# A change to a kernel

A Trainium2 kernel in raw Bass. Each change is traced through the code before it is run; then its result is given, and at the end why.

## The inputs

From the reference program:

~~~python
kernel_name = 'mk_cond_seq_d1_seqx_r4_61c717'
~~~

The reference program's inputs, by name, type and shape:

~~~text
x: float32 [128, 64, 256]
cond_2048: float32 [128, 512]
mask_BxSx1_fk1: float32 [128, 64, 1]
L0_cond_ln_w: float32 [256]
L0_cond_ln_b: float32 [256]
L0_cond_Wq: float32 [256, 256]
L0_cond_bq: float32 [256]
L0_cond_Wk: float32 [256, 256]
L0_cond_bk: float32 [256]
L0_cond_Wv: float32 [256, 256]
L0_cond_bv: float32 [256]
L0_cond_W_emb: float32 [512, 512]
L0_cond_b_emb: float32 [512]
L0_cond_ln2_w: float32 [256]
L0_cond_ln2_b: float32 [256]
L0_cond_W_out: float32 [256, 256]
L0_cond_b_out: float32 [256]
~~~

## The kernel

This version passes the check below. Parts that the changes do not touch are left out, as marked.

~~~python
import numpy as np
import concourse.bass as bass
from concourse import mybir
from contextlib import ExitStack
def build_layer(nc, x, cond_t, columns_in, b_qvk, mask_rows, wq, wk, wv, w_emb, w_out, b_out, out):
    fp32 = mybir.dt.float32
    f32r = mybir.dt.float32r
    ALU = mybir.AluOpType
    ACT = mybir.ActivationFunctionType
    AX = mybir.AxisListType
    P = 128
    ROWS, D = x.shape
    BATCH, SEQ = mask_rows.shape
    HEADS = 8
    DH = D // HEADS
# ... lines 16 to 23 stand in the diff
    AW = DH + 1
    EPS = 1e-5
    ctx = ExitStack()
    with ctx:
        def sb(name, shape, dt=fp32):
# ... lines 29 to 35 stand in the diff
        w_k_lo = sb("w_k_lo", [P, C, D], f32r)
        w_o_hi = sb("w_o_hi", [P, C, D], f32r)
        w_o_lo = sb("w_o_lo", [P, C, D], f32r)
        bo_all = sb("bo_all", [P, D])
        ident = sb("ident", [P, P])
# ... lines 41 to 47 stand in the diff
        lnw, lnb, ln2w, ln2b = (small[:, n * C:n * C + C] for n in range(4))
        b_e = small[:, 4 * C:6 * C]
        mask_c = small[:, 6 * C:]
        emb = sb("emb", [P, 2 * C, BATCH])
        brow = sb("brow", [1, 3 * D])
# ... lines 53 to 60 stand in the diff
        xhat = sb("xhat", [P, 2, T, D])
        xt_hi = sb("xt_hi", [P, C, GT], f32r)
        xt_lo = sb("xt_lo", [P, C, GT], f32r)
        kmax = sb("kmax", [P, C, GB])
        k_t = sb("k_t", [P, 2, C, GT])
        qmax = sb("qmax", [P, T, HEADS])
        q_s = sb("q_s", [P, 2, T, D])
        v_s = sb("v_s", [P, 2, T, HEADS, AW])
        e_k = sb("e_k", [P, T, D])
        kv = sb("kv", [P, GB, C, AW])
        rk = sb("rk", [P, 2, GB // 2, C])
        q_t = sb("q_t", [P, C, GT])
        rq = sb("rq", [P, T * C, HC])
        y_s = sb("y_s", [P, T, D])
        ystat = sb("ystat", [P, T, 6])
        ymv = sb("ymv", [P, T, 2])
        yr = sb("yr", [P, 4, T])
        z_s = sb("z_s", [P, C, GT])
        th = sb("th", [P, C, GT])
        h_s = sb("h_s", [P, C, GT])
        h_hi = sb("h_hi", [P, C, GT], f32r)
        h_lo = sb("h_lo", [P, C, GT], f32r)
        w_qv = q_t
        w_o = y_s[:, 0:C, :]
        w_k = y_s[:, C:2 * C, :]
        w_e = [z_s, h_s]
        cond = th[:, 0, :].rearrange("p (c b) -> p c b", c=EC)
        tanh_c = th[:, 1, :].rearrange("p (c b) -> p c b", c=EC)
        def bank(name):
            return ctx.enter_context(nc.psum_tensor(name, [P, 512], fp32))
        by = ctx.enter_context(nc.psum_tensor("by", [P, HC, 512], fp32))
        be = [by[:, 0, :], by[:, 1, :]]
        bt = [by[:, 2, :], by[:, 3, :]]
        bk_ = [bank("bk0"), bank("bk1")]
# ... lines 95 to 98 left out
        mask_in = sem("mask_in")
# ... lines 100 to 106 left out
        pick_d = sem("pick_d")
        sel_d = sem("sel_d")
        x_in = [sem("x_in0"), sem("x_in1")]
        stored = sem("stored")
# ... lines 111 to 118 left out
        n_ready = sem("n_ready")
# ... lines 120 to 122 left out
        xstat_d = sem("xstat_d")
        xmv_d = sem("xmv_d")
        xr_d = sem("xr_d")
        xhat_d = sem("xhat_d")
        xt_d = sem("xt_d")
        hi_d = sem("hi_d")
        lo_d = sem("lo_d")
        k_d = sem("k_d")
        kmax_d = sem("kmax_d")
        ksub_d = sem("ksub_d")
        kexp_d = sem("kexp_d")
        qv_d = sem("qv_d")
        v_d = sem("v_d")
        qmax_d = sem("qmax_d")
        qsub_d = sem("qsub_d")
        qexp_d = sem("qexp_d")
        ekt_d = sem("ekt_d")
        ek_d = sem("ek_d")
        att_d = sem("att_d")
        rk_d = sem("rk_d")
        kv_d = sem("kv_d")
        eqt_d = sem("eqt_d")
        qt_d = sem("qt_d")
        y_d = sem("y_d")
        rq_d = sem("rq_d")
        ys_d = sem("ys_d")
        ystat_d = sem("ystat_d")
        ymv_d = sem("ymv_d")
        yve_d = sem("yve_d")
        yr_d = sem("yr_d")
        yhat_d = sem("yhat_d")
# ... lines 154 to 156 left out
        th_d = sem("th_d")
        h_d = sem("h_d")
        hhi_d = sem("hhi_d")
        hlo_d = sem("hlo_d")
        xb_d = sem("xb_d")
        o_d = sem("o_d")
        res_d = sem("res_d")
        block = ctx.enter_context(nc.Block())
        def wait(eng, s, n):
            if isinstance(n, int) and n <= 0:
                return
            eng.wait_ge(s, n)
        def wait_apart(eng, s, n):
            wait(eng, s, n)
            if not isinstance(n, int):
                eng.nop(nofuse=True)
        def steps(eng, body, after_first=None):
            def at(i):
                body(i, i % 2, i + 1 < G, 0 <= i < G, 0 <= i - 1 < G, 0 <= i - 2 < G)
            at(-1)
            if after_first:
# ... lines 178 to 209 stand in the diff
            sp.dma_start(w_qv[:, :, D:2 * D], wv.rearrange("(c p) n -> p c n", p=P)).then_inc(wqv_in, 16)
            sp.dma_start(w_o, w_out.rearrange("(c p) n -> p c n", p=P)).then_inc(wo_in, 16)
# ... lines 212 to 233 stand in the diff
            pool.memset(neg_half[:, :], -0.5).then_inc(pool_init, 1)
            pool.wait_ge(id_zero, 1)
            pool.affine_select(out=ident[:, :], in_=ident[:, :], compare_op=ALU.not_equal, fill=1.0, base=0,
                               pattern=[[-1, P]], channel_multiplier=1).then_inc(pool_init, 1)
# ... lines 238 to 250 stand in the diff
                    if isinstance(g, int) and g == 0:
                        pool.wait_ge(mod_ready, C)
                    for c in range(C):
                        wait(pool, zs_d, 2 * g + c + 1)
                        shift(nc.gpsimd, g, c).then_inc(z_d, 1)
                if N:
# ... lines 257 to 303 stand in the diff
                              .rearrange("(c p) n -> p c n", p=P)).then_inc(we_in, 16)
# ... lines 305 to 352 stand in the diff
                        for j in range(2 * C):
                            nc.scalar.activation(emb[:, j, :], be[1][:, j * BATCH:(j + 1) * BATCH], ACT.Identity,
                                                 scale=0.5, bias=b_e[:, j:j + 1]).then_inc(emb_out, 1)
                    v_tile(i, par, 0)
                    v_tile(i, par, 1)
                if O:
# ... lines 359 to 382 stand in the diff
            steps(act, body)
        @block.vector
        def _(dve):
            done = [0]
            def link(ins):
                done[0] += 1
                ins.then_inc(setup_v, 1)
                dve.wait_ge(setup_v, done[0])
            def x_stats(g, parity):
# ... lines 392 to 402 stand in the diff
                link(nc.vector.tensor_tensor(lnb, lnb, lnw, ALU.subtract))
                link(nc.vector.memset(fold[:, :, :], 1.0))
                for c in range(C):
# ... lines 406 to 417 stand in the diff
                nc.vector.tensor_tensor(lo[:, :, :], w, hi[:, :, :].bitcast(fp32),
                                        ALU.subtract).then_inc(weights_ready, 1)
            def weights_k():
                dve.wait_ge(wk_in, 16)
                dve.wait_ge(beta_done, 1)
                for c in range(C):
                    last = nc.vector.scalar_tensor_tensor(w_k[:, c, :], w_k[:, c, :], lnw[:, c:c + 1],
                                                          bk_[0][:, 0:D], ALU.mult, ALU.add)
                link(last)
                split(w_k, w_k_hi, w_k_lo)
                dve.wait_ge(tanh_c_ready, 1)
                nc.vector.scalar_tensor_tensor(tanh_c[:, :, :], tanh_c[:, :, :], 1.0, cond[:, :, :],
                                               ALU.add, ALU.mult).then_inc(silu_c_ready, 1)
            def weights_qv():
                dve.wait_ge(wqv_in, 32)
                dve.wait_ge(beta_done, 2)
                for c in range(C):
                    last = nc.vector.scalar_tensor_tensor(w_qv[:, c, :], w_qv[:, c, :], lnw[:, c:c + 1],
                                                          bv_[0][:, :], ALU.mult, ALU.add)
                link(last)
                split(w_qv[:, :, :], w_qv_hi, w_qv_lo)
            def weights_o():
                dve.wait_ge(wo_in, 16)
                link(nc.vector.tensor_scalar(w_o, w_o, 0.5, None, ALU.mult))
                split(w_o, w_o_hi, w_o_lo)
            def modulation():
                dve.wait_ge(emb_out, 2 * C)
                link(nc.vector.tensor_scalar(emb[:, 0:C, :], emb[:, 0:C, :], 1.0, None, ALU.add))
                for c in range(C):
                    nc.vector.tensor_scalar(mod_scale[:, c, :], emb[:, c, :], ln2w[:, c:c + 1], None,
                                            ALU.mult)
                    nc.vector.scalar_tensor_tensor(mod_shift[:, c, :], emb[:, c, :], ln2b[:, c:c + 1],
                                                   emb[:, C + c, :], ALU.mult, ALU.add).then_inc(mod_ready, 1)
            def weights_k_o():
                weights_k()
                weights_o()
# ... lines 454 to 486 stand in the diff
                for c in range(C):
# ... lines 488 to 500 stand in the diff
                if N:
                    x_stats(i + 1, 1 - par)
                if B:
# ... lines 504 to 571 stand in the diff
        @block.tensor
        def _(pe):
            def mm(dst, lhsT, rhs, start, stop):
                return nc.tensor.matmul(dst, lhsT, rhs, start=start, stop=stop)
            def beta(dst, w, b0, n):
                for c in range(C):
                    mm(dst[:, 0:n], fold[:, c, :], w[:, c, :], c == 0, False)
                mm(dst[:, 0:n], inv_row[:, :], brow[:, b0:b0 + n], False, True).then_inc(beta_done, 1)
# ... lines 580 to 583 left out
            beta(bk_[0], w_k, 2 * D, D)
            pe.wait_ge(wqv_in, 32)
            beta(bv_[0], w_qv, 0, 2 * D)
            def emb_products():
                pe.wait_ge(silu_c_ready, 1)
                pe.wait_ge(we_in, 32)
                for j in range(2 * C):
                    for c in range(EC):
                        last = mm(be[1][:, j * BATCH:(j + 1) * BATCH], w_e[c // 2][:, c % 2, j * P:(j + 1) * P],
                                  tanh_c[:, c, :], c == 0, c == EC - 1)
# ... lines 594 to 601 stand in the diff
                parts = [(xt_hi, w_qv_hi), (xt_hi, w_qv_lo), (xt_lo, w_qv_hi)]
                for n, (a, w) in enumerate(parts):
                    for c in range(C):
                        last = mm(bqv[t][:, :], a[:, c, tok], w[:, c, :], n + c == 0,
                                  n == len(parts) - 1 and c == C - 1)
                last.then_inc(qv_d, 1)
            def exp_k_transposed(g, par):
                if isinstance(g, int) and g == 0:
# ... lines 610 to 628 stand in the diff
            def body(i, par, N, F, B, O):
# ... lines 630 to 638 stand in the diff
                if B:
                    exp_k_transposed(i - 1, par)
# ... lines 641 to 678 stand in the diff
                            col = (t * C + c) * AW
                            for h in range(HC):
                                ch = c * P + h * DH
                                last = mm(be[e][h * DH:h * DH + DH, col:col + AW], e_k[rows, t, ch:ch + DH],
                                          v_s[rows, 1 - par, t, c * HC + h, :], True, True)
                    last.then_inc(att_d, 1)
                if F:
                    if isinstance(i, int) and i == 0:
                        emb_products()
                        pe.wait_ge(weights_ready, 3)
                    qv_tile(i, 0)
                    qv_tile(i, 1)
                if B:
# ... lines 692 to 698 stand in the diff
                            for h in range(HC):
                                rows = slice(h * DH, h * DH + DH)
                                last = mm(by[e * SEQ:e * SEQ + SEQ, h, col:col + AW],
# ... lines 702 to 716 stand in the diff
                            for c in range(C):
                                mm(dst, h_hi[:, c, tok], w_o_hi[:, c, :], c == 0, False)
                                mm(dst, h_hi[:, c, tok], w_o_lo[:, c, :], False, False)
                            if t == 0:
                                wait(pe, hlo_d, 2 * g + 2)
                            for c in range(C):
                                last = mm(dst, h_lo[:, c, tok], w_o_hi[:, c, :], False, c == C - 1)
                        last.then_inc(o_d, 1)
            steps(pe, body)
_ARGS = ["x", "cond_t", "columns_in", "b_qvk", "mask_rows", "wq", "wk", "wv", "w_emb", "w_out", "b_out"]
def kernel(x, cond_2048, mask_BxSx1_fk1, L0_cond_ln_w, L0_cond_ln_b, L0_cond_Wq, L0_cond_bq, L0_cond_Wk, L0_cond_bk,
# ... lines 728 to 732 left out
    P = 128
    def columns(v):
        return np.ascontiguousarray(np.asarray(v).reshape(-1, P).T)
    mask = np.asarray(mask_BxSx1_fk1)
    vectors = [L0_cond_ln_w, L0_cond_ln_b, L0_cond_ln2_w, L0_cond_ln2_b, L0_cond_b_emb, mask.reshape(-1)]
    arrays = [np.asarray(x).reshape(b * s, d), np.ascontiguousarray(np.asarray(cond_2048).T),
              np.concatenate([columns(v) for v in vectors], axis=1),
# ... lines 740 to 751 left out
~~~

## The check

Each version is built for the chip and then run in the instruction-level simulator with its race detector on. The run must end, and the outputs must be finite and agree with the reference within bounds. A version can fail by a data race, a semaphore race, a deadlock, NaN or inf, wrong values, a read of memory that it has not written, or a refusal by the build. The simulator fills memory that was never written with NaN and refuses most reads of bytes that still belong to an earlier tile. The race detector takes semaphore waits and drains, with what follows from them, as order. Queue order serves between TensorE's matmuls and transposes, except in the row-tile case below; on another engine it does not order a compute instruction's write after an earlier compute instruction's read, whatever the distance. It also counts as data races, when nothing orders them, two engines on one PSUM bank and 32-partition quadrant, reads included; two matmuls from different row tiles of one tiling mode into one bank and quadrant; and two Pool instructions in which different Q7 cores both read or both write the same 16 partitions, the cores being counted from each operand's start partition. A wait on an engine's compute instruction covers its earlier compute instructions. Most reads of SBUF or PSUM bytes last written under another tensor's name are refused, padding included.

## Change 1, to the kernel above

~~~diff
--- before.py
+++ after.py
@@ -16,8 +16,11 @@
     C = D // P
     HC = HEADS // C
     GT = 512
-    G = ROWS // GT
     T = GT // P
+    TILES = [4] * 15 + [2, 2]
+    G = len(TILES)
+    R = ROWS // GT
+    LOOP = 5
     GB = GT // SEQ
     E = cond_t.shape[0]
     EC = E // P
@@ -29,7 +32,7 @@
             return ctx.enter_context(nc.sbuf_tensor(name, shape, dt))
         def sem(name):
             return ctx.enter_context(nc.semaphore(name))
-        x_all = sb("x_all", [P, G, T * D])
+        x_all = sb("x_all", [P, ROWS // P, D])
         w_qv_hi = sb("w_qv_hi", [P, C, 2 * D], f32r)
         w_qv_lo = sb("w_qv_lo", [P, C, 2 * D], f32r)
         w_k_hi = sb("w_k_hi", [P, C, D], f32r)
@@ -41,7 +44,7 @@
         mod_scale = sb("mod_scale", [P, C, BATCH])
         mod_shift = sb("mod_shift", [P, C, BATCH])
         n_all = sb("n_all", [P, GT], f32r)
-        pick = sb("pick", [P, G])
+        pick = sb("pick", [P, R])
         sel = sb("sel", [P, 2, P], f32r)
         neg_half = sb("neg_half", [P, T])
         small = sb("small", [P, 6 * C + ROWS // P])
@@ -53,8 +56,8 @@
         fold = sb("fold", [P, C, P])
         inv_row = sb("inv_row", [1, P])
         mask_r = sb("mask_r", [P, GT])
-        n_hi = n_all[0:G, :]
-        n_lo = n_all[32:32 + G, :]
+        n_hi = n_all[0:R, :]
+        n_lo = n_all[32:32 + R, :]
         xstat = sb("xstat", [P, T, 6])
         xmv = sb("xmv", [P, T, 2])
         xr = sb("xr", [P, 4, T])
@@ -178,32 +181,45 @@
                 after_first()
             for i in (0, 1, 2):
                 at(i)
-            with eng.Fori(1, G // 2 - 1) as turn:
+            with eng.Fori(1, LOOP + 1) as turn:
                 body(2 * turn + 1, 1, True, True, True, True)
                 body(2 * turn + 2, 0, True, True, True, True)
-            for i in range(G - 1, G + 2):
+            for i in range(2 * LOOP + 3, G + 2):
                 at(i)
         def last_step(i):
             return isinstance(i, int) and i == G + 1
         def last_y(i):
             return isinstance(i, int) and i == G
         def shift(eng, g, c):
-            z = z_s[:, c, :].rearrange("p (b s) -> p b s", s=SEQ)
-            return eng.tensor_tensor(z, z, mod_shift[:, c, span(g, GB)].unsqueeze(2).broadcast_to([P, GB, SEQ]),
+            n = size(g) * P
+            z = z_s[:, c, 0:n].rearrange("p (b s) -> p b s", s=SEQ)
+            return eng.tensor_tensor(z, z, mod_shift[:, c, batches(g)].unsqueeze(2).broadcast_to([P, n // SEQ, SEQ]),
                                      ALU.add)
-        def h_low(eng, c):
-            return eng.tensor_tensor(h_lo[:, c, :], h_s[:, c, :], h_hi[:, c, :].bitcast(fp32), ALU.subtract)
-        x_h = x.rearrange("(g t p) d -> g p t d", t=T, p=P)
-        o_h = out.rearrange("(g t p) d -> g p t d", t=T, p=P)
-        def group_of(tensor, g):
-            return tensor[:, g:g + 1, :] if isinstance(g, int) else tensor[:, bass.ds(g, 1), :]
-        def span(g, n):
-            return slice(g * n, g * n + n) if isinstance(g, int) else bass.ds(g * n, n)
+        def h_low(eng, g, c):
+            n = size(g) * P
+            return eng.tensor_tensor(h_lo[:, c, 0:n], h_s[:, c, 0:n], h_hi[:, c, 0:n].bitcast(fp32), ALU.subtract)
+        x_h = x.rearrange("(n p) d -> p n d", p=P)
+        o_h = out.rearrange("(n p) d -> p n d", p=P)
+        def tile0(g):
+            return sum(TILES[0:g]) if isinstance(g, int) else g * T
+        def pairs(g):
+            return tile0(g) // 2 if isinstance(g, int) else g * 2
+        def size(g):
+            return TILES[g] if isinstance(g, int) else T
+        def cut(first, n):
+            return slice(first, first + n) if isinstance(first, int) else bass.ds(first, n)
+        def x_of(g):
+            return x_all[:, cut(tile0(g), size(g)), :]
+        def x_tile(g, t):
+            return x_all[:, cut(tile0(g) + t, 1), :].rearrange("p n d -> p (n d)")
+        def batches(g):
+            return cut(tile0(g) * 2, size(g) * 2)
+        def last_pair(g, e):
+            return pairs(g) + (min(e, size(g) // 2 - 1) if isinstance(g, int) else e) + 1
         @block.sync
         def _(sp):
             def load_x(g, parity):
-                sp.dma_start(group_of(x_all, g).rearrange("p g (t d) -> p (g t) d", t=T),
-                             x_h[span(g, 1)].rearrange("g p t d -> p (g t) d")).then_inc(x_in[parity], 16)
+                sp.dma_start(x_of(g), x_h[:, cut(tile0(g), size(g)), :]).then_inc(x_in[parity], 16)
             sp.dma_start(w_k, wk.rearrange("(c p) n -> p c n", p=P)).then_inc(wk_in, 16)
             load_x(0, 0)
             sp.dma_start(w_qv[:, :, 0:D], wq.rearrange("(c p) n -> p c n", p=P)).then_inc(wqv_in, 16)
@@ -212,22 +228,21 @@
             load_x(1, 1)
             sp.dma_start(bo_all[:, :], b_out[None, :].broadcast_to([P, D])).then_inc(bo_in, 16)
             def store(g):
-                wait(sp, res_d, 2 * g + 2)
-                sp.dma_start(o_h[span(g, 1)].rearrange("g p t d -> p (g t) d"),
-                             group_of(x_all, g).rearrange("p g (t d) -> p (g t) d", t=T)).then_inc(stored, 16)
+                wait(sp, res_d, pairs(g + 1))
+                sp.dma_start(o_h[:, cut(tile0(g), size(g)), :], x_of(g)).then_inc(stored, 16)
             def body(i, par, N, F, B, O):
                 if N and not (isinstance(i, int) and i < 1):
-                    wait(sp, xstat_d, 4 * i)
+                    wait(sp, xstat_d, tile0(i))
                     load_x(i + 1, 1 - par)
                 if O and not (isinstance(i, int) and i < 3):
                     store(i - 3)
             steps(sp, body)
-            for e in range(2):
-                sp.wait_ge(res_d, 2 * (G - 1) + e + 1)
-                sp.dma_start(o_h[G - 1][:, 2 * e:2 * e + 2, :],
-                             x_all[:, G - 1, 2 * e * D:(2 * e + 2) * D].rearrange("p (t d) -> p t d", d=D)
-                             ).then_inc(stored, 16)
-            sp.wait_ge(stored, 16 * (G + 1))
+            last = tile0(G - 1)
+            for e in range(size(G - 1) // 2):
+                sp.wait_ge(res_d, pairs(G - 1) + e + 1)
+                sp.dma_start(o_h[:, last + 2 * e:last + 2 * e + 2, :],
+                             x_all[:, last + 2 * e:last + 2 * e + 2, :]).then_inc(stored, 16)
+            sp.wait_ge(stored, 16 * (G - 1 + size(G - 1) // 2))
         @block.gpsimd
         def _(pool):
             pool.memset(ident[:, :], 0.0).then_inc(id_zero, 1)
@@ -238,13 +253,13 @@
             pool.memset(inv_row[:, :], 1.0 / D).then_inc(pool_init, 1)
             pool.memset(n_all[:, :].bitcast(fp32), 0.0).then_inc(n_zero, 1)
             pool.wait_ge(pool_init, 2)
-            nc.gpsimd.tensor_tensor(pick[:, :], ident[:, 0:G], ident[:, 32:32 + G], ALU.add).then_inc(pick_d, 1)
+            nc.gpsimd.tensor_tensor(pick[:, :], ident[:, 0:R], ident[:, 32:32 + R], ALU.add).then_inc(pick_d, 1)
             pool.wait_ge(pick_d, 1)
             pool.memset(v_s[:, :, :, :, DH:AW], 1.0).then_inc(pool_init, 1)
             def select(g, parity):
                 wait(pool, k_d, 2 * g - 2)
                 nc.gpsimd.tensor_copy(sel[:, parity, :],
-                                      pick[:, span(g, 1)].broadcast_to([P, P])).then_inc(sel_d, 1)
+                                      pick[:, cut(tile0(g) // T if isinstance(g, int) else g, 1)].broadcast_to([P, P])).then_inc(sel_d, 1)
             def body(i, par, N, F, B, O):
                 if O and not last_step(i):
                     g = i - 2
@@ -257,47 +272,49 @@
                     g = i + 1
                     if isinstance(g, int) and g == 0:
                         pool.wait_ge(pool_init, 1)
-                    wait(pool, xhat_d, 4 * g)
-                    wait_apart(pool, xmv_d, 4 * g + 4)
-                    nc.gpsimd.tensor_scalar(xr[:, 0, :], xmv[:, :, 1], 1.0, EPS, ALU.mult, ALU.add).then_inc(xr_d, 1)
+                    wait(pool, xhat_d, tile0(g))
+                    wait_apart(pool, xmv_d, tile0(g + 1))
+                    n = size(g)
+                    nc.gpsimd.tensor_scalar(xr[:, 0, 0:n], xmv[:, 0:n, 1], 1.0, EPS, ALU.mult, ALU.add).then_inc(xr_d, 1)
                     wait(pool, xr_d, 4 * g + 1)
-                    nc.gpsimd.tensor_tensor(xr[:, 1, :], xr[:, 0, :], neg_half[:, :], ALU.pow).then_inc(xr_d, 1)
+                    nc.gpsimd.tensor_tensor(xr[:, 1, 0:n], xr[:, 0, 0:n], neg_half[:, 0:n], ALU.pow).then_inc(xr_d, 1)
                     wait(pool, xr_d, 4 * g + 2)
-                    nc.gpsimd.tensor_tensor(xr[:, 2, :], xmv[:, :, 0], xr[:, 1, :], ALU.mult).then_inc(xr_d, 1)
+                    nc.gpsimd.tensor_tensor(xr[:, 2, 0:n], xmv[:, 0:n, 0], xr[:, 1, 0:n], ALU.mult).then_inc(xr_d, 1)
                     wait_apart(pool, xr_d, 4 * g + 3)
-                    nc.gpsimd.tensor_scalar(xr[:, 3, :], xr[:, 2, :], -1.0, 1.0, ALU.mult, ALU.add).then_inc(xr_d, 1)
+                    nc.gpsimd.tensor_scalar(xr[:, 3, 0:n], xr[:, 2, 0:n], -1.0, 1.0, ALU.mult, ALU.add).then_inc(xr_d, 1)
                     select(g, 1 - par)
                 if O and not last_step(i):
                     g = i - 2
                     for c in range(C):
                         wait(pool, hhi_d, 2 * g + c + 1)
-                        wait(pool, o_d, 2 * g)
-                        h_low(nc.gpsimd, c).then_inc(hlo_d, 1)
-                if B:
-                    g = i - 1
-                    wait(pool, yhat_d, 4 * g)
+                        wait(pool, o_d, pairs(g))
+                        h_low(nc.gpsimd, g, c).then_inc(hlo_d, 1)
+                if B:
+                    g = i - 1
+                    n = size(g)
+                    wait(pool, yhat_d, tile0(g))
                     wait(pool, yve_d, 2 * g + 2)
-                    nc.gpsimd.tensor_tensor(yr[:, 1, :], yr[:, 0, :], neg_half[:, :], ALU.pow).then_inc(yr_d, 1)
+                    nc.gpsimd.tensor_tensor(yr[:, 1, 0:n], yr[:, 0, 0:n], neg_half[:, 0:n], ALU.pow).then_inc(yr_d, 1)
                     wait(pool, yr_d, 2 * g + 1)
-                    nc.gpsimd.tensor_tensor(yr[:, 3, :], yr[:, 2, :], yr[:, 1, :], ALU.mult).then_inc(yr_d, 1)
+                    nc.gpsimd.tensor_tensor(yr[:, 3, 0:n], yr[:, 2, 0:n], yr[:, 1, 0:n], ALU.mult).then_inc(yr_d, 1)
                     wait_apart(pool, yr_d, 2 * g + 2)
-                    for t in range(T) if not last_y(i) else (0, 1):
+                    for t in range(n // 2 if last_y(i) else n):
                         nc.gpsimd.tensor_scalar(y_s[:, t, :], y_s[:, t, :], yr[:, 1, t:t + 1], yr[:, 3, t:t + 1],
                                                 ALU.mult, ALU.add).then_inc(yhat_d, 1)
                 if F:
                     g = i
                     if isinstance(g, int) and g == 0:
                         pool.wait_ge(bo_in, 16)
-                    wait(pool, xhat_d, 4 * g + 4)
-                    xg = group_of(x_all, g).rearrange("p g (t d) -> p (g t) d", t=T)
-                    nc.gpsimd.tensor_tensor(xg, xg, bo_all[:, :].unsqueeze(1).broadcast_to([P, T, D]),
+                    wait(pool, xhat_d, tile0(g + 1))
+                    nc.gpsimd.tensor_tensor(x_of(g), x_of(g),
+                                            bo_all[:, :].unsqueeze(1).broadcast_to([P, size(g), D]),
                                             ALU.add).then_inc(xb_d, 1)
             steps(pool, body)
         @block.scalar
         def _(act):
             act.dma_start(small[:, :], columns_in).then_inc(small_in, 16)
             act.dma_start(brow[:, :], b_qvk[None, :]).then_inc(brow_in, 16)
-            act.dma_start(mask_r[0:G, :], mask_rows.rearrange("(g b) s -> g (b s)", b=GB)).then_inc(mask_in, 16)
+            act.dma_start(mask_r[0:R, :], mask_rows.rearrange("(g b) s -> g (b s)", b=GB)).then_inc(mask_in, 16)
             act.dma_start(cond[:, :, :], cond_t.rearrange("(c p) b -> p c b", p=P)).then_inc(cond_in, 16)
             for n in range(2):
                 act.dma_start(w_e[n][:, :, :], w_emb[n * 2 * P:(n + 1) * 2 * P, :]
@@ -305,48 +322,48 @@
             act.wait_ge(cond_in, 16)
             nc.scalar.activation(tanh_c[:, :, :], cond[:, :, :], ACT.Tanh, scale=0.5).then_inc(tanh_c_ready, 1)
             def v_tile(i, par, t):
-                wait(act, qv_d, 4 * i + t + 1)
+                wait(act, qv_d, tile0(i) + t + 1)
                 if t == 0:
                     wait(act, att_d, i - 1)
                 nc.scalar.activation(v_s[:, par, t, :, 0:DH],
                                      bqv[t][:, D:2 * D].rearrange("p (h d) -> p h d", d=DH), ACT.Copy,
-                                     scale=mask_c[:, i * T + t:i * T + t + 1] if isinstance(i, int)
-                                     else mask_c[:, bass.ds(i * T + t, 1)]).then_inc(v_d, 1)
+                                     scale=mask_c[:, cut(tile0(i) + t, 1)]).then_inc(v_d, 1)
             def body(i, par, N, F, B, O):
                 if F:
                     for c in range(C):
                         wait(act, xt_d, 2 * i + c + 1)
-                        wait(act, qv_d, 4 * i)
-                        nc.scalar.activation(xt_hi[:, c, :], bt[c][:, :], ACT.Copy).then_inc(hi_d, 1)
-                if B:
-                    g = i - 1
-                    for e in range(2):
-                        wait(act, ekt_d, 2 * g + e + 1)
+                        wait(act, qv_d, tile0(i))
+                        nc.scalar.activation(xt_hi[:, c, 0:size(i) * P], bt[c][:, 0:size(i) * P], ACT.Copy).then_inc(hi_d, 1)
+                if B:
+                    g = i - 1
+                    for e in range(size(g) // 2):
+                        wait(act, ekt_d, pairs(g) + e + 1)
                         wait(act, att_d, g)
                         nc.scalar.activation(e_k[:, 2 * e:2 * e + 2, :].rearrange("p t d -> p (t d)"), be[e][:, :],
                                              ACT.Copy).then_inc(ek_d, 1)
                 if B:
                     g = i - 1
-                    for e in range(2):
-                        wait(act, qsub_d, 4 * g + 2 * e + 2)
+                    for e in range(size(g) // 2):
+                        wait(act, qsub_d, tile0(g) + 2 * e + 2)
                         q2 = q_s[:, 1 - par, 2 * e:2 * e + 2, :].rearrange("p t d -> p (t d)")
                         nc.scalar.activation(q2, q2, ACT.Exp).then_inc(qexp_d, 1)
                 if F:
                     for c in range(C):
                         wait(act, ksub_d, 2 * i + c + 1)
-                        nc.scalar.activation(k_t[:, par, c, :], k_t[:, par, c, :], ACT.Exp).then_inc(kexp_d, 1)
+                        kk = k_t[:, par, c, 0:size(i) * P]
+                        nc.scalar.activation(kk, kk, ACT.Exp).then_inc(kexp_d, 1)
                 if B:
                     g = i - 1
                     wait(act, y_d, g)
                     for c in range(C):
                         wait(act, eqt_d, 2 * g + c + 1)
-                        nc.scalar.activation(q_t[:, c, :], bt[c][:, :], ACT.Copy).then_inc(qt_d, 1)
+                        nc.scalar.activation(q_t[:, c, 0:size(g) * P], bt[c][:, 0:size(g) * P], ACT.Copy).then_inc(qt_d, 1)
                 if O:
                     g = i - 2
                     for c in range(C):
                         wait(act, z_d, 2 * g + c + 1)
                         wait(act, h_d, 2 * g)
-                        nc.scalar.activation(th[:, c, :], z_s[:, c, :], ACT.Tanh, scale=0.5).then_inc(th_d, 1)
+                        nc.scalar.activation(th[:, c, 0:size(g) * P], z_s[:, c, 0:size(g) * P], ACT.Tanh, scale=0.5).then_inc(th_d, 1)
                 if F:
                     if isinstance(i, int) and i == 0:
                         act.wait_ge(emb_done, 1)
@@ -359,24 +376,23 @@
                     g = i - 2
                     for c in range(C):
                         wait(act, h_d, 2 * g + c + 1)
-                        wait(act, o_d, 2 * g)
-                        nc.scalar.activation(h_hi[:, c, :], h_s[:, c, :], ACT.Copy).then_inc(hhi_d, 1)
+                        wait(act, o_d, pairs(g))
+                        nc.scalar.activation(h_hi[:, c, 0:size(g) * P], h_s[:, c, 0:size(g) * P], ACT.Copy).then_inc(hhi_d, 1)
                 if N:
                     g = i + 1
                     wait(act, xr_d, 4 * g + 4)
                     wait(act, xt_d, 2 * g - 2)
-                    for t in range(T):
+                    for t in range(size(g)):
                         nc.scalar.activation(xhat[:, 1 - par, t, :],
-                                             group_of(x_all, g)[:, :, t * D:t * D + D].rearrange("p g n -> p (g n)"),
-                                             ACT.Identity, scale=xr[:, 1, t:t + 1],
+                                             x_tile(g, t), ACT.Identity, scale=xr[:, 1, t:t + 1],
                                              bias=xr[:, 3, t:t + 1]).then_inc(xhat_d, 1)
                 if F:
-                    v_tile(i, par, 2)
-                    v_tile(i, par, 3)
+                    for t in range(2, size(i)):
+                        v_tile(i, par, t)
                 if B and last_y(i):
                     g = i - 1
                     wait(act, yr_d, 2 * g + 2)
-                    for t in (2, 3):
+                    for t in range(size(g) // 2, size(g)):
                         nc.scalar.activation(y_s[:, t, :], y_s[:, t, :], ACT.Identity, scale=yr[:, 1, t:t + 1],
                                              bias=yr[:, 3, t:t + 1]).then_inc(yhat_d, 1)
             act.wait_ge(small_in, 16)
@@ -392,11 +408,10 @@
                 first = isinstance(g, int)
                 wait(dve, x_in[parity], 16 * (g // 2 + 1) if first else 8 * (g - parity) + 16)
                 wait(dve, xr_d, 4 * g)
-                for t in range(T):
-                    nc.vector.bn_stats(xstat[:, t, :], group_of(x_all, g)[:, :, t * D:t * D + D]
-                                       .rearrange("p g n -> p (g n)")).then_inc(xstat_d, 1)
-                for t in range(T):
-                    wait_apart(dve, xstat_d, 4 * g + t + 1)
+                for t in range(size(g)):
+                    nc.vector.bn_stats(xstat[:, t, :], x_tile(g, t)).then_inc(xstat_d, 1)
+                for t in range(size(g)):
+                    wait_apart(dve, xstat_d, tile0(g) + t + 1)
                     nc.vector.bn_aggr(xmv[:, t, :], xstat[:, t, :]).then_inc(xmv_d, 1)
             def fold_and_mask():
                 dve.wait_ge(small_in, 16)
@@ -406,12 +421,12 @@
                     nc.vector.tensor_scalar(fold[:, c, :], fold[:, c, :], lnb[:, c:c + 1], 1.0 / D,
                                             ALU.mult, ALU.mult).then_inc(fold_ready, 1)
                 dve.wait_ge(mask_in, 16)
-                link(nc.vector.tensor_scalar(mask_r[0:G, :], mask_r[0:G, :], -1.0, 1.0, ALU.mult, ALU.add))
-                link(nc.vector.tensor_scalar(mask_r[0:G, :], mask_r[0:G, :], -1000000.0, None, ALU.mult))
+                link(nc.vector.tensor_scalar(mask_r[0:R, :], mask_r[0:R, :], -1.0, 1.0, ALU.mult, ALU.add))
+                link(nc.vector.tensor_scalar(mask_r[0:R, :], mask_r[0:R, :], -1000000.0, None, ALU.mult))
                 dve.wait_ge(n_zero, 1)
-                nc.vector.tensor_copy(n_hi, mask_r[0:G, :]).then_inc(n_ready, 1)
+                nc.vector.tensor_copy(n_hi, mask_r[0:R, :]).then_inc(n_ready, 1)
                 dve.wait_ge(n_ready, 1)
-                nc.vector.tensor_tensor(n_lo, mask_r[0:G, :], n_hi.bitcast(fp32),
+                nc.vector.tensor_tensor(n_lo, mask_r[0:R, :], n_hi.bitcast(fp32),
                                         ALU.subtract).then_inc(n_ready, 1)
             def split(w, hi, lo):
                 link(nc.vector.tensor_copy(hi[:, :, :], w))
@@ -454,33 +469,35 @@
             def q_tiles(i, par, tiles):
                 q = [b[:, 0:D].rearrange("p (h d) -> p h d", d=DH) for b in bqv]
                 for t in tiles:
-                    wait(dve, v_d, 4 * i + t + 1)
-                    wait(dve, qsub_d, 4 * i + t - 3)
+                    wait(dve, v_d, tile0(i) + t + 1)
+                    wait(dve, qsub_d, tile0(i) + t - 3)
                     nc.vector.tensor_reduce(out=qmax[:, t, :], in_=q[t], axis=AX.X, op=ALU.max).then_inc(qmax_d, 1)
                 for t in tiles:
                     if t == 0:
                         wait(dve, eqt_d, 2 * i - 2)
-                    wait(dve, qmax_d, 4 * i + t + 1)
+                    wait(dve, qmax_d, tile0(i) + t + 1)
                     nc.vector.tensor_tensor(q_s[:, par, t, :].rearrange("p (h d) -> p h d", d=DH), q[t],
                                             qmax[:, t, :].unsqueeze(2).broadcast_to([P, HEADS, DH]),
                                             ALU.subtract).then_inc(qsub_d, 1)
             def z_scaled(g):
+                n = size(g) * P
                 for c in range(C):
                     wait(dve, yt_d, 2 * g + c + 1)
                     wait(dve, h_d, 2 * g)
                     nc.vector.tensor_tensor(
-                        z_s[:, c, :].rearrange("p (b s) -> p b s", s=SEQ),
-                        be[c][:, :].rearrange("p (b s) -> p b s", s=SEQ),
-                        mod_scale[:, c, span(g, GB)].unsqueeze(2).broadcast_to([P, GB, SEQ]),
+                        z_s[:, c, 0:n].rearrange("p (b s) -> p b s", s=SEQ),
+                        be[c][:, 0:n].rearrange("p (b s) -> p b s", s=SEQ),
+                        mod_scale[:, c, batches(g)].unsqueeze(2).broadcast_to([P, n // SEQ, SEQ]),
                         ALU.mult).then_inc(zs_d, 1)
                     if isinstance(g, int) and last_step(g + 2):
                         wait(dve, zs_d, 2 * g + c + 1)
                         shift(nc.vector, g, c).then_inc(z_d, 1)
             def body(i, par, N, F, B, O):
                 if F:
+                    n = size(i) * P
                     for c in range(C):
                         wait(dve, hi_d, 2 * i + c + 1)
-                        nc.vector.tensor_tensor(xt_lo[:, c, :], bt[c][:, :], xt_hi[:, c, :].bitcast(fp32),
+                        nc.vector.tensor_tensor(xt_lo[:, c, 0:n], bt[c][:, 0:n], xt_hi[:, c, 0:n].bitcast(fp32),
                                                 ALU.subtract).then_inc(lo_d, 1)
                     if isinstance(i, int) and i == 0:
                         weights_qv()
@@ -488,13 +505,13 @@
                     if F:
                         wait(dve, k_d, 2 * i + c + 1)
                         wait(dve, ksub_d, 2 * i + c - 1)
-                        kk = bk_[c][:, :].rearrange("p (b s) -> p b s", s=SEQ)
-                        nc.vector.tensor_reduce(out=kmax[:, c, :], in_=kk, axis=AX.X, op=ALU.max).then_inc(kmax_d, 1)
+                        kk = bk_[c][:, 0:n].rearrange("p (b s) -> p b s", s=SEQ)
+                        nc.vector.tensor_reduce(out=kmax[:, c, 0:n // SEQ], in_=kk, axis=AX.X, op=ALU.max).then_inc(kmax_d, 1)
                         wait(dve, kmax_d, 2 * i + c + 1)
                         if c == 0:
-                            wait(dve, ekt_d, 2 * i - 2)
-                        nc.vector.tensor_tensor(k_t[:, par, c, :].rearrange("p (b s) -> p b s", s=SEQ), kk,
-                                                kmax[:, c, :].unsqueeze(2).broadcast_to([P, GB, SEQ]),
+                            wait(dve, ekt_d, pairs(i - 1))
+                        nc.vector.tensor_tensor(k_t[:, par, c, 0:n].rearrange("p (b s) -> p b s", s=SEQ), kk,
+                                                kmax[:, c, 0:n // SEQ].unsqueeze(2).broadcast_to([P, n // SEQ, SEQ]),
                                                 ALU.subtract).then_inc(ksub_d, 1)
                     if O and c == 0:
                         z_scaled(i - 2)
@@ -504,68 +521,71 @@
                     g = i - 1
                     wait(dve, att_d, g + 1)
                     wait(dve, kv_d, 2 * g)
-                    sums = [be[e][:, 0:GB // 2 * C * AW].rearrange("p (b c n) -> p b c n", c=C, n=AW)
+                    n = size(g)
+                    sums = [be[e][:, 0:n * C * AW].rearrange("p (b c n) -> p b c n", c=C, n=AW)
                             for e in range(2)]
                     for e in range(2):
-                        nc.vector.reciprocal(rk[:, e, :, :], sums[e][:, :, :, DH]).then_inc(rk_d, 1)
+                        nc.vector.reciprocal(rk[:, e, 0:n, :], sums[e][:, :, :, DH]).then_inc(rk_d, 1)
                     wait(dve, y_d, g)
                     for e in range(2):
                         wait(dve, rk_d, 2 * g + e + 1)
                         nc.vector.tensor_tensor(
-                            kv[:, e:GB:2, :, :], sums[e],
-                            rk[:, e, :, :].unsqueeze(3).broadcast_to([P, GB // 2, C, AW]),
+                            kv[:, e:2 * n:2, :, :], sums[e],
+                            rk[:, e, 0:n, :].unsqueeze(3).broadcast_to([P, n, C, AW]),
                             ALU.mult).then_inc(kv_d, 1)
                 if O:
                     g = i - 2
                     for c in range(C):
                         wait(dve, th_d, 2 * g + c + 1)
                         wait(dve, hlo_d, 2 * g)
-                        nc.vector.scalar_tensor_tensor(h_s[:, c, :], th[:, c, :], 1.0, z_s[:, c, :],
+                        n = size(g) * P
+                        nc.vector.scalar_tensor_tensor(h_s[:, c, 0:n], th[:, c, 0:n], 1.0, z_s[:, c, 0:n],
                                                        ALU.add, ALU.mult).then_inc(h_d, 1)
                     if last_step(i):
                         for c in range(C):
                             wait(dve, hhi_d, 2 * g + c + 1)
-                            wait(dve, o_d, 2 * g)
-                            h_low(nc.vector, c).then_inc(hlo_d, 1)
+                            wait(dve, o_d, pairs(g))
+                            h_low(nc.vector, g, c).then_inc(hlo_d, 1)
                 if F:
                     q_tiles(i, par, (0, 1))
                 if B:
                     g = i - 1
-                    y_of = by[:, :, 0:T * C * AW].rearrange("p h (j n) -> p j h n", n=AW)
-                    TC = T * C // 2
+                    n = size(g)
+                    y_of = by[:, :, 0:n * C * AW].rearrange("p h (j n) -> p j h n", n=AW)
+                    TC = 2 * C
                     wait(dve, yt_d, 2 * g)
-                    wait(dve, ys_d, 2 * g)
+                    wait(dve, ys_d, pairs(g))
                     wait(dve, yr_d, 2 * g)
                     wait(dve, y_d, g + 1)
-                    nc.vector.reciprocal(rq[:, :, :], y_of[:, :, :, DH]).then_inc(rq_d, 1)
+                    nc.vector.reciprocal(rq[:, 0:n * C, :], y_of[:, :, :, DH]).then_inc(rq_d, 1)
                     wait(dve, rq_d, g + 1)
-                    for n in range(2):
-                        half = slice(n * TC, n * TC + TC)
+                    for m in range(n // 2):
+                        half = slice(m * TC, m * TC + TC)
                         nc.vector.tensor_tensor(
-                            y_s[:, 2 * n:2 * n + 2, :].rearrange("p t (c h d) -> p (t c) h d", c=C, h=HC),
+                            y_s[:, 2 * m:2 * m + 2, :].rearrange("p t (c h d) -> p (t c) h d", c=C, h=HC),
                             y_of[:, half, :, 0:DH],
                             rq[:, half, :].unsqueeze(3).broadcast_to([P, TC, HC, DH]),
                             ALU.mult).then_inc(ys_d, 1)
-                    for t in range(T):
-                        wait(dve, ys_d, 2 * g + t // 2 + 1)
+                    for t in range(n):
+                        wait(dve, ys_d, pairs(g) + t // 2 + 1)
                         nc.vector.bn_stats(ystat[:, t, :], y_s[:, t, :]).then_inc(ystat_d, 1)
-                    for t in range(T):
-                        wait_apart(dve, ystat_d, 4 * g + t + 1)
+                    for t in range(n):
+                        wait_apart(dve, ystat_d, tile0(g) + t + 1)
                         nc.vector.bn_aggr(ymv[:, t, :], ystat[:, t, :]).then_inc(ymv_d, 1)
-                    wait(dve, yhat_d, 4 * g)
-                    wait_apart(dve, ymv_d, 4 * g + 4)
-                    nc.vector.tensor_scalar(yr[:, 0, :], ymv[:, :, 1], 1.0, EPS, ALU.mult, ALU.add).then_inc(yve_d, 1)
-                    nc.vector.tensor_scalar(yr[:, 2, :], ymv[:, :, 0], -1.0, None, ALU.mult).then_inc(yve_d, 1)
+                    wait(dve, yhat_d, tile0(g))
+                    wait_apart(dve, ymv_d, tile0(g + 1))
+                    nc.vector.tensor_scalar(yr[:, 0, 0:n], ymv[:, 0:n, 1], 1.0, EPS, ALU.mult, ALU.add).then_inc(yve_d, 1)
+                    nc.vector.tensor_scalar(yr[:, 2, 0:n], ymv[:, 0:n, 0], -1.0, None, ALU.mult).then_inc(yve_d, 1)
                 if isinstance(i, int) and i == 0:
                     modulation()
-                if F:
+                if F and size(i) > 2:
                     q_tiles(i, par, (2, 3))
                 if O:
                     g = i - 2
                     wait(dve, xb_d, g + 1)
-                    for e in range(2):
-                        wait(dve, o_d, 2 * g + e + 1)
-                        xg = group_of(x_all, g)[:, :, 2 * e * D:2 * e * D + 2 * D].rearrange("p g n -> p (g n)")
+                    for e in range(size(g) // 2):
+                        wait(dve, o_d, pairs(g) + e + 1)
+                        xg = x_all[:, cut(tile0(g) + 2 * e, 2), :].rearrange("p n d -> p (n d)")
                         nc.vector.tensor_tensor(xg, bv_[e][:, :], xg, ALU.add).then_inc(res_d, 1)
             fold_and_mask()
             steps(dve, body, weights_k_o)
@@ -594,8 +614,10 @@
                 last.then_inc(emb_done, 1)
             def qv_tile(i, t):
                 if t < 2:
-                    wait(pe, qsub_d, 4 * i + t - 3)
-                    wait(pe, res_d, 2 * (i - 3) + t + 1)
+                    if not (isinstance(i, int) and i < 1):
+                        wait(pe, qsub_d, tile0(i - 1) + t + 1)
+                    if not (isinstance(i, int) and i < 3):
+                        wait(pe, res_d, last_pair(i - 3, t))
                 else:
                     wait(pe, ksub_d, 2 * i + t - 1)
                 tok = slice(t * P, t * P + P)
@@ -610,19 +632,19 @@
                     pe.wait_ge(emb_out, 2 * C)
                     pe.wait_ge(pool_init, 4)
                 wait(pe, kexp_d, 2 * g + 2)
-                for e in range(2):
-                    wait(pe, ys_d, 2 * (g - 1) + 2)
+                for e in range(size(g) // 2):
+                    wait(pe, ys_d, pairs(g))
                     for t in (2 * e, 2 * e + 1):
                         for c in range(C):
                             last = nc.tensor.transpose(be[e][:, (t % 2) * D + c * P:(t % 2) * D + c * P + P],
                                                        k_t[:, 1 - par, c, t * P:t * P + P], ident[:, :])
                     last.then_inc(ekt_d, 1)
             def y_transposed(g, B):
-                wait(pe, yhat_d, 4 * g + 4)
+                wait(pe, yhat_d, tile0(g + 1))
                 for c in range(C):
                     if B:
-                        wait(pe, ek_d, 2 * g + c + 3)
-                    for t in range(T):
+                        wait(pe, ek_d, last_pair(g + 1, c))
+                    for t in range(size(g)):
                         last = nc.tensor.transpose(be[c][:, t * P:t * P + P], y_s[:, t, c * P:c * P + P],
                                                    ident[:, :])
                     last.then_inc(yt_d, 1)
@@ -630,9 +652,10 @@
                 if F:
                     for c in range(C):
                         if c == 0:
-                            wait(pe, xhat_d, 4 * i + 4)
-                        wait(pe, ys_d, 2 * (i - 2) + 2)
-                        for t in range(T):
+                            wait(pe, xhat_d, tile0(i + 1))
+                        if not (isinstance(i, int) and i < 2):
+                            wait(pe, ys_d, pairs(i - 1))
+                        for t in range(size(i)):
                             last = nc.tensor.transpose(bt[c][:, t * P:t * P + P], xhat[:, par, t, c * P:c * P + P],
                                                        ident[:, :])
                         last.then_inc(xt_d, 1)
@@ -641,38 +664,44 @@
                 for c in range(C):
                     if F:
                         out_c = slice(c * P, c * P + P)
-                        wait_apart(pe, qsub_d, 4 * i + c - 1)
+                        if not (isinstance(i, int) and i < 1):
+                            if size(i - 1) > 2:
+                                wait_apart(pe, qsub_d, tile0(i - 1) + c + 3)
+                            else:
+                                wait(pe, ksub_d, 2 * i + c - 1)
+                        n = size(i) * P
                         if isinstance(i, int) and i == 0 and c == 0:
                             pe.wait_ge(n_ready, 2)
                             pe.wait_ge(weights_ready, 1)
                         if c == 0:
                             wait(pe, sel_d, i + 1)
-                        mm(bk_[c][:, :], sel[:, par, :], n_all[:, :], True, False)
+                        first = tile0(i) % T * P if isinstance(i, int) else 0
+                        mm(bk_[c][:, 0:n], sel[:, par, :], n_all[:, first:first + n], True, False)
                         wait(pe, hi_d, 2 * i + 2)
                         for j in range(C):
-                            mm(bk_[c][:, :], w_k_hi[:, j, out_c], xt_hi[:, j, :], False, False)
-                            mm(bk_[c][:, :], w_k_lo[:, j, out_c], xt_hi[:, j, :], False, False)
+                            mm(bk_[c][:, 0:n], w_k_hi[:, j, out_c], xt_hi[:, j, 0:n], False, False)
+                            mm(bk_[c][:, 0:n], w_k_lo[:, j, out_c], xt_hi[:, j, 0:n], False, False)
                         wait(pe, lo_d, 2 * i + 2)
                         for j in range(C):
-                            last = mm(bk_[c][:, :], w_k_hi[:, j, out_c], xt_lo[:, j, :], False, j == C - 1)
+                            last = mm(bk_[c][:, 0:n], w_k_hi[:, j, out_c], xt_lo[:, j, 0:n], False, j == C - 1)
                         last.then_inc(k_d, 1)
                     if O and c == 0:
                         y_transposed(i - 2, B)
                 if B:
                     g = i - 1
-                    wait(pe, qexp_d, 2 * g + 2)
+                    wait(pe, qexp_d, pairs(g + 1))
                     for c in range(C):
                         wait(pe, lo_d, 2 * (g + 1) + c + 1 if F else 2 * G)
-                        for t in range(T):
+                        for t in range(size(g)):
                             last = nc.tensor.transpose(bt[c][:, t * P:t * P + P], q_s[:, 1 - par, t, c * P:c * P + P],
                                                        ident[:, :])
                         last.then_inc(eqt_d, 1)
                 if B:
                     g = i - 1
-                    wait(pe, ek_d, 2 * g + 2)
+                    wait(pe, ek_d, pairs(g + 1))
                     wait(pe, zs_d, 2 * g)
-                    wait_apart(pe, v_d, 4 * g + 4)
-                    for b in range(GB):
+                    wait_apart(pe, v_d, tile0(g + 1))
+                    for b in range(2 * size(g)):
                         t, e = b // 2, b % 2
                         rows = slice(e * SEQ, e * SEQ + SEQ)
                         for c in range(C):
@@ -692,7 +721,7 @@
                     g = i - 1
                     wait(pe, kv_d, 2 * g + 2)
                     wait(pe, qt_d, 2 * g + 2)
-                    for b in range(GB):
+                    for b in range(2 * size(g)):
                         t, e = b // 2, b % 2
                         for c in range(C):
                             col = (t * C + c) * AW
@@ -702,15 +731,15 @@
                                           q_t[rows, c, b * SEQ:b * SEQ + SEQ], kv[rows, b, c, :], True, True)
                     last.then_inc(y_d, 1)
                 if F:
-                    qv_tile(i, 2)
-                    qv_tile(i, 3)
+                    for t in range(2, size(i)):
+                        qv_tile(i, t)
                 if O:
                     g = i - 2
                     wait(pe, hhi_d, 2 * g + 2)
-                    for e in range(2):
-                        wait(pe, qsub_d, 4 * i + e + 1 if F else 4 * G)
+                    for e in range(size(g) // 2):
+                        wait(pe, qsub_d, tile0(i) + e + 1 if F else tile0(G))
                         if not F:
-                            wait(pe, res_d, 2 * g + e - 1)
+                            wait(pe, res_d, last_pair(g - 1, e))
                         for t in (2 * e, 2 * e + 1):
                             tok = slice(t * P, t * P + P)
                             dst = bv_[e][:, (t % 2) * D:(t % 2) * D + D]
~~~

### Trace

1. The diff, in order.
   - Constants: `TILES = [4] * 15 + [2, 2]`, `G = 17`, `R` for the mask groups, `LOOP = 5`. `x_all` becomes `[P, ROWS // P, D]`; `pick`, `n_hi` and `n_lo` use `R`.
   - `steps`: new loop bounds.
   - Helpers `tile0`, `pairs`, `size`, `cut`, `x_of`, `x_tile`, `batches`, `last_pair` replace `group_of` and `span`; `shift` and `h_low` take widths.
   - SP: loads, stores and the tail use tile counts (`x_in`, `xstat_d`, `res_d`, `stored`).
   - Pool: `xr`, `yr`, `y_s`, `x_all` are cut to `size(g)`; waits on `xhat_d`, `xmv_d`, `yhat_d`, `o_d`; `select` maps a group to a mask row.
   - ACT: `v_tile`, `xt_hi`, `e_k`, `q_s`, `k_t`, `q_t`, `th`, `h_hi`, `xhat` are cut; waits on `qv_d`, `ekt_d`, `qsub_d`, `o_d`.
   - DVE: statistics, `q_tiles`, `z_scaled`, `kmax`, `ksub`, `kv`, `rq`, `y_s`, residual; waits on `ekt_d`, `ys_d`, `yhat_d`, `o_d`.
   - PE: `qv_tile`, the transposes, the K product and its mask columns, attention, output; waits on `qsub_d`, `res_d`, `ys_d`, `ek_d`, `v_d`.

2. Loop coverage. With `LOOP = 5`, `turn` runs 1 to 5 and the bodies are i = 3 to 12; then `range(13, 19)` gives 13 to 18 = G + 1. Parity continues (13 is odd). In the loop the largest group touched is i + 1 = 13, of four tiles, so the symbolic `size(g) = T` and `tile0(g) = g * T` are true there. The steps -1, 0, 1, 2 and 13 to 18 use Python integers. This closes.

3. The helpers at integer ends. `return sum(TILES[0:g]) if isinstance(g, int) else g * T`: g = 0 gives 0, g = 15 gives 60, g = 16 gives 62, g = 17 gives 64. A negative g is another matter: `TILES[0:-1]` is a Python slice that leaves out only the last entry, so `tile0(-1)` is 62 and not -4, and `pairs(-1)` is 31. The old form `2 * i - 2` went negative at an early step and `wait` dropped it through `if isinstance(n, int) and n <= 0`. Question: does any call reach these helpers with g = -1 and no guard?

4. SP. `wait(sp, xstat_d, tile0(i))` stands under `not (... i < 1)`, so i is at least 1. `store(i - 3)` is guarded with i < 3, so g is at least 0; the tail waits for `pairs(16) + 1 = 32`, and `stored` reaches 16 * 17 = 272, equal to `16 * (G - 1 + size(G - 1) // 2)`. `load_x(16)` uses parity 0 with nine increments of 16, which fits the wait at `16 * (g // 2 + 1)`. No negative argument here.

5. Pool and ACT. In N the group is i + 1, at least 0: `tile0(0) = 0`, skipped. In B and O, g = i - 1 and i - 2 are non-negative under their flags. In F, `tile0(i)` and `tile0(g + 1)` are non-negative. `select` for 16 takes `62 // 4 = 15`, the same mask row as group 15. Clean on both queues.

6. PE. `qv_tile` guards `tile0(i - 1)` with i < 1 and `last_pair(i - 3, t)` with i < 3. The xhat transposes guard `pairs(i - 1)` with i < 2. The K product guards `size(i - 1)` and `tile0(i - 1)` with i < 1. `exp_k_transposed` has g = i - 1 at least 0, with `pairs(0) = 0`. `last_pair(g - 1, e)` is reached only without F, where g is 15 or 16. Nothing negative on this queue.

7. DVE. In the F part of `body`, inside `for c in range(C)`, the lines are `if c == 0:` and `wait(dve, ekt_d, pairs(i - 1))`. The guard on the branch is only F, true for i = 0, and `at(0)` passes the integer 0. So n = `pairs(-1)` = `62 // 2` = 31. It is a positive integer, and `wait` issues `eng.wait_ge(ekt_d, 31)` on DVE at step 0, before the first subtraction into `k_t`. For i = 1 the call gives `pairs(0) = 0`, and for i = 2 it gives 2, as the double buffer needs; only i = 0 is wrong.

8. Can `ekt_d` reach 31 without DVE going on? Its printed increments are `last.then_inc(ekt_d, 1)` in `exp_k_transposed`, at most two per group. PE calls that for g = 0 at i = 1, after `wait(pe, kexp_d, 2 * g + 2)`, that is 2. `kexp_d` rises on ACT after `wait(act, ksub_d, 2 * i + c + 1)`, that is 1 for c = 0. `ksub_d` rises on the very DVE subtraction that stands behind the wait on `ekt_d`. So DVE waits for PE, PE for ACT, and ACT for DVE: a closed cycle. Even before i = 1, PE stops in `qv_tile(0, 2)` at `wait(pe, ksub_d, 2 * i + t - 1)`, which is 1. No other increment of `ekt_d` is printed, and reaching 31 would take some sixteen groups.

9. Could another fault come earlier? What runs before the stop is step -1 and part of step 0: setup, `x_stats(0, 0)`, xr, xhat for group 0, the transposes, hi and lo, and K for c = 0. `x_tile` gives one 256-wide row of `x_all`, loaded by `load_x(0, 0)` and awaited through `x_in`; `n_all[:, 0:512]` is the whole mask row as before; `bk_[0][:, 0:512]` is one bank. `xr[:, 0, 0:4]` and its neighbours have the old widths and waits. The SBUF total changes by a handful of bytes: `x_all` keeps 64 * D elements and `pick` keeps 16 columns. The operands are narrower slices of shapes already in use, and no race shows in these first instructions.

10. The remaining places, briefly. `kv[:, e:2 * n:2, :, :]` with n = 2 has two entries, matching `be[e][:, 0:n * C * AW]`. `rq[:, 0:n * C, :]` with TC = 4 and m = 0 covers two tiles. With size 2, only `be[0]` is transposed into for K and `e_k`; `last_pair(g + 1, c)` caps the wait at what ACT signals. For group 16, `batches(16)` starts at 124 with four entries. These sit at steps that the stalled run does not reach.

11. Weighing. The wait of step 7 is unconditional and independent of schedule: it is met at i = 0 on DVE, and step 8 shows that its count depends on work behind it. No build error or race precedes it in the printed lines. The forecast is a hang at the first trip, with DVE held at `ekt_d` ≥ 31, ACT at `ksub_d` ≥ 1 and PE behind them.

Verdict before the run: it deadlocks (chance of passing: 2 in 100).

### Result

The version deadlocked.

~~~text
DeadlockException: Deadlock detected!
simulate(): machine quiescent with 60 timeline(s) still parked — deadlock:
  core 0 I-1266: parked on SemWait { wait: SyncWait { sync_type: semaphore, id: 143, ant_name: Some("ekt_d"), wait_mode: sem_ge_imm, wait_value: Some(31), wait_reg: None }, receive_overhead_ns: 7 }
  core 0 I-191: parked on SemWait { wait: SyncWait { sync_type: semaphore, id: 128, ant_name: Some("xmv_d"), wait_mode: sem_ge_imm, wait_value: Some(8), wait_reg: None }, receive_overhead_ns: 35 }
  core 0 I-2422: parked on SemWait { wait: SyncWait { sync_type: semaphore, id: 136, ant_name: Some("ksub_d"), wait_mode: sem_ge_imm, wait_value: Some(1), wait_reg: None }, receive_overhead_ns: 29 }
[cut]
~~~

## Trying a fix

Steps 7 and 8 found it: the message's `ekt_d` wait for 31 on I-1266 is `pairs(-1)` at DVE step 0, and I-2422 is parked on `ksub_d` 1 behind it. The repair must skip this wait at `i = 0`. The message is cut.

~~~diff
--- before.py
+++ after.py
@@ -509,5 +509,5 @@
                         nc.vector.tensor_reduce(out=kmax[:, c, 0:n // SEQ], in_=kk, axis=AX.X, op=ALU.max).then_inc(kmax_d, 1)
                         wait(dve, kmax_d, 2 * i + c + 1)
-                        if c == 0:
+                        if c == 0 and not (isinstance(i, int) and i < 1):
                             wait(dve, ekt_d, pairs(i - 1))
                         nc.vector.tensor_tensor(k_t[:, par, c, 0:n].rearrange("p (b s) -> p b s", s=SEQ), kk,
~~~

Group 0 has no earlier reader of `k_t`, so skipping the wait is safe; later counts stay. The risk is a fault in the short groups. For group 16 the `qsub_d` wait of `q_tiles` asks only 59, but `v_d` 63 follows `qsub_d` 61 through PE and ACT. The totals close: `res_d` 32, `qsub_d` 64, `ek_d` 32. The symbolic slices are untried in simulation, so some doubt remains. Chance of passing: 87 in 100.

The patched version passed the check.

The run confirms that the rest of the change holds in the simulator, short groups included; the patched version was not run on a chip. The patch cures the fault: only step 0 loses a wait, which had nothing to protect, and later steps keep theirs, so no overlap and no part of the change is given up. `tile0(-1)` still gives 62, but no other printed call reaches it with a negative group.

## Why change 1 failed

The deciding rule comes from the code: `wait` drops only integers `<= 0`, while the slice `TILES[0:-1]` still yields a positive sum. Before the change the count was `2 * i - 2`, which is -2 at `i = 0` and was dropped. A chip would hang too: the Trainium skill's page on debugging hangs lists unsatisfiable semaphore waits as a cause (not run).

The trace in hindsight. Step 7 decided it, on step 3's arithmetic, and step 8 closed the cycle.

Step 9 is false in "What runs before the stop is ... K for c = 0". On PE at i = 0 the K product for c = 1 has no printed wait on the stalled subtraction, and `emb_products()`, `qv_tile(0, 0)` and `qv_tile(0, 1)` also precede the `ksub_d` wait in `qv_tile(0, 2)`. Its "handful of bytes" is loose too: the resized `x_all` and `pick` keep their sizes, so the printed change leaves the SBUF total as it was. The verdict depends on neither.

The recounts hold: 272 for `stored`, 144 for group 16's load, 32 for the last pair, and the 31st `ekt_d` increment in the sixteenth group. Step 10's short-group checks concern steps that the failing run did not reach; the patched version keeps those lines and passed in the simulator.

To carry over. When a linear semaphore count such as `2 * i - 2` is replaced by a prefix sum over a Python list, evaluate it at the first steps: a negative slice end can yield a large positive count where the old formula gave a dropped wait.
